# A change to a kernel

A Trainium2 kernel in Tile for eight cores. Each change is traced through the code before it is run; then its result is given, and at the end why.

## The inputs

From the reference program:

~~~python
kernel_name = 'mk_conv_attn_hybrid_d2_conv_nchw256_r2_5fb6e2'
~~~

The reference program's inputs, by name, type and shape, before any split over the cores:

~~~text
x: bfloat16 [8, 128, 32, 32]
L0_conv_bn_gamma: bfloat16 [128]
L0_conv_bn_beta: bfloat16 [128]
L0_conv_bn_mean: bfloat16 [128]
L0_conv_bn_var: bfloat16 [128]
L0_conv_dw_w: bfloat16 [128]
L0_conv_pw_w: bfloat16 [384, 128]
L0_conv_out_w: bfloat16 [128, 128]
L0_conv_out_b: bfloat16 [128]
L1_attn_w_qkv: bfloat16 [384, 128]
L1_attn_w_proj: bfloat16 [128, 128]
L1_attn_qn_w: bfloat16 [2]
L1_attn_kn_w: bfloat16 [2]
L1_ffn_Wr: bfloat16 [128, 8]
L1_ffn_br: bfloat16 [8]
L1_ffn_W1: bfloat16 [8, 128, 128]
L1_ffn_b1: bfloat16 [8, 128]
L1_ffn_g1: bfloat16 [8, 128]
L1_ffn_be1: bfloat16 [8, 128]
L1_ffn_m1: bfloat16 [8, 128]
L1_ffn_v1: bfloat16 [8, 128]
L1_ffn_W2: bfloat16 [8, 128, 128]
L1_ffn_b2: bfloat16 [8, 128]
L1_ffn_g2: bfloat16 [8, 128]
L1_ffn_be2: bfloat16 [8, 128]
L1_ffn_m2: bfloat16 [8, 128]
L1_ffn_v2: bfloat16 [8, 128]
L1_ffn_Wo: bfloat16 [8, 128, 128]
L1_ffn_bo: bfloat16 [8, 128]
~~~

## The kernel

This version passes the check below.

~~~python
from contextlib import ExitStack
import ml_dtypes
import numpy as np
from concourse import mybir
F32 = mybir.dt.float32
BF = mybir.dt.bfloat16
ALU = mybir.AluOpType
ACTF = mybir.ActivationFunctionType
AX = mybir.AxisListType
NB = 8
EARLY = 3
LANES = 5
DMAFROM = 2
GROUPS = [list(range(8))]
RING = (3, 2)
MB = 3
SAFE = 60.0
GUARD = 2
def input_shard_spec():
    return {"x": (("core_a", "core_b", "hbm"), None, None, None)}
def _consts():
    p = np.arange(128)
    ident = np.eye(128)
    qmask = ((p[:, None] % 32) // 2 == np.arange(16)[None, :]) * 1.0
    onehot = (p[:, None] // 32 == np.arange(4)[None, :]) * 1.0
    j = np.arange(64)
    m1 = (64 + j[None, :] >= p[:, None]) * 1.0
    m0 = (j[None, :] >= (p[:, None] % 64)) * 1.0
    a = np.concatenate([ident, qmask, onehot, m0, m1], axis=1)
    kt = np.arange(8)
    sel = ((p % 32)[:, None, None] == 4 * kt[None, :, None] + (p // 32)[None, None, :]) * 1.0
    pk = np.where((p >= 32) & (p < 40), p - 32, p)
    sel8 = np.broadcast_to((pk[:, None, None] == kt[None, :, None]), (128, 8, 128)) * 1.0
    return (
        a.astype(ml_dtypes.bfloat16),
        sel.reshape(128, 1024).astype(ml_dtypes.bfloat16),
        sel8.reshape(128, 1024).astype(ml_dtypes.bfloat16),
        sel8[:8].reshape(8, 1024).astype(np.float32),
    )
def kernel(tc, ins, outs):
    nc = tc.nc
    V, S, PE, G = nc.vector, nc.scalar, nc.tensor, nc.gpsimd
    ca, csel, csel8, csel8f = _consts()
    d_ca = nc.inline_tensor(ca, name="k_ca")
    d_sel = nc.inline_tensor(csel, name="k_sel")
    d_sel8 = nc.inline_tensor(csel8, name="k_sel8")
    d_sel8f = nc.inline_tensor(csel8f, name="k_sel8f")
    d_cm = nc.inline_tensor(np.triu(np.full((128, 128), -1e30), 1).astype(ml_dtypes.bfloat16), name="k_cm")
    d_r = [nc.dram_tensor("r_bounce%d" % i, [4, 32, 128], BF) for i in range(NB)]
    x = ins["x"]
    out = outs[0].rearrange("b c h w -> c b (h w)")
    with (
        tc.sbuf_pool(name="const", bufs=1) as cp,
        tc.sbuf_pool(name="work", bufs=2) as wp,
        tc.psum_pool(name="misc", bufs=1) as mp,
        ExitStack() as fast,
    ):
        turn = [0]
        slow = [False]
        e0p = fast.enter_context(tc.sbuf_pool(name="e0", bufs=6))
        ep = fast.enter_context(tc.sbuf_pool(name="eoff", bufs=5))
        sp = fast.enter_context(tc.psum_pool(name="sring", bufs=1))
        op = fast.enter_context(tc.psum_pool(name="opool", bufs=1))
        def scap():
            return RING[turn[0] % len(RING)]
        def sbank():
            n, i = scap(), turn[0] % len(RING)
            turn[0] += 1
            return sp.tile([128, n, 512], F32, tag="S%d" % i, name="S"), n
        lane = ["f"]
        def misc(shape, dt=F32):
            return mp.tile(shape, dt, tag="m" + lane[0], name="m")
        x_sb = cp.tile([128, 1024], BF, name="x_sb")
        bnp = cp.tile([128, 5], BF, name="bnp")
        pw_ld = cp.tile([128, 3, 128], BF, name="pw_ld")
        c_a = cp.tile([128, ca.shape[1]], BF, name="c_a")
        bn = [ins["L0_conv_bn_" + k].rearrange("(p o) -> p o", o=1) for k in ("var", "gamma", "beta", "mean")]
        bn.append(ins["L0_conv_dw_w"].rearrange("(p o) -> p o", o=1))
        S.dma_start(out=x_sb[:], in_=x.rearrange("b c h w -> (b c) (h w)"))
        nc.sync.dma_start(out=bnp[:, 0:1], in_=bn[0])
        G.dma_start(out=bnp[:, 1:2], in_=bn[1])
        nc.sync.dma_start(out=pw_ld[:], in_=ins["L0_conv_pw_w"].rearrange("(a p) c -> p a c", p=128))
        S.dma_start(out=bnp[:, 4:5], in_=bn[4])
        G.dma_start(out=bnp[:, 2:3], in_=bn[2])
        nc.sync.dma_start(out=c_a[:], in_=d_ca[:, :])
        S.dma_start(out=bnp[:, 3:4], in_=bn[3])
        sel = cp.tile([128, 8, 128], BF, name="sel")
        G.dma_start(out=sel[:], in_=d_sel[:, :].rearrange("p (a b) -> p a b", a=8))
        wo_ld = cp.tile([128, 2, 128], BF, name="wo_ld")
        nc.sync.dma_start(out=wo_ld[:, 0, :], in_=ins["L0_conv_out_w"][:, :])
        nc.sync.dma_start(out=wo_ld[:, 1, :], in_=ins["L1_attn_w_proj"][:, :])
        pads = cp.tile([128, 128], BF, name="pads")
        V.memset(pads[:], 0.0)
        nc.sync.dma_start(out=pads[0:1, :], in_=ins["L0_conv_out_b"].rearrange("(o p) -> o p", o=1))
        wq_ld = cp.tile([128, 3, 128], BF, name="wq_ld")
        nc.sync.dma_start(out=wq_ld[:], in_=ins["L1_attn_w_qkv"].rearrange("(a p) c -> p a c", p=128))
        sel8 = cp.tile([128, 8, 128], BF, name="sel8")
        nc.sync.dma_start(out=sel8[:], in_=d_sel8[:, :].rearrange("p (a b) -> p a b", a=8))
        qkw = cp.tile([128, 2, 2], BF, name="qkw")
        for i, k in enumerate(("qn", "kn")):
            nc.sync.dma_start(out=qkw[:, i, :], in_=ins[f"L1_attn_{k}_w"][:].partition_broadcast(128))
        wr = cp.tile([128, 8], BF, name="wr")
        nc.sync.dma_start(out=wr[:], in_=ins["L1_ffn_Wr"][:, :])
        brb = cp.tile([128, 8], BF, name="brb")
        nc.sync.dma_start(out=brb[:], in_=ins["L1_ffn_br"][:].partition_broadcast(128))
        bop = cp.tile([128, 128], BF, name="bop")
        V.memset(bop[:], 0.0)
        nc.sync.dma_start(out=bop[0:8, :], in_=ins["L1_ffn_bo"][:, :])
        sel8f = cp.tile([8, 8, 128], F32, name="sel8f")
        nc.sync.dma_start(out=sel8f[:], in_=d_sel8f[:, :].rearrange("p (a b) -> p a b", a=8))
        p8 = cp.tile([8, 10, 128], BF, name="p8")
        for i, k in enumerate(("v1", "v2", "g1", "g2", "b1", "b2", "m1", "m2", "be1", "be2")):
            nc.sync.dma_start(out=p8[:, i, :], in_=ins["L1_ffn_" + k][:, :])
        wl = []
        for k in ("W1", "W2", "Wo"):
            w = cp.tile([128, 8, 128], BF, name="ld_" + k)
            nc.sync.dma_start(out=w[:], in_=ins["L1_ffn_" + k].rearrange("e d h -> d e h"))
            wl.append(w)
        W1l, W2l, Wo = wl
        ident = c_a[:, 0:128]
        qmask = c_a[:, 128:144]
        onehot = c_a[:, 144:148]
        m0 = c_a[:, 148:212]
        m1 = c_a[:, 212:276]
        Kt = cp.tile([128, 1024], BF, name="Kt")
        V6o = cp.tile([128, 8, 64, 6], BF, name="V6o")
        V6d = [cp.tile([128, 4, 16, 6], BF, name=f"V6d{i}") for i in range(4)]
        T = cp.tile([128, 8, 128], F32, name="T")
        wTp = [cp.tile([128, 128], BF, name=f"wTp{i}") for i in range(2)]
        G.memset(V6o[:], 1.0)
        for i in range(4):
            G.memset(V6d[i][:], 0.0)
            G.memset(V6d[i][0:64, :, 0:8, 2:3], 1.0)
            G.memset(V6d[i][64:128, :, 8:16, 2:3], 1.0)
            G.memset(V6d[i][:, :, :, 5:6], 1.0)
        for i in range(2):
            G.memset(wTp[i][:], 0.0)
        eps5 = cp.tile([128, 1], F32, name="eps5")
        V.memset(eps5[:], 1e-5)
        eps6 = cp.tile([128, 1], F32, name="eps6")
        V.memset(eps6[:], 1e-6)
        eps3 = cp.tile([128, 1], F32, name="eps3")
        V.memset(eps3[:], 1e-3)
        S.preload_act_table_set("natural_log_exp_and_others")
        def rsqrt(out_ap, in_ap, eps, shape, scale=1.0):
            n = in_ap.shape[0]
            tmp = wp.tile(shape, F32, tag="rs%d%s" % (shape[1], lane[0]), name="rs")
            S.activation(tmp[0:n], in_ap, ACTF.Ln, bias=eps[0:n], scale=scale)
            S.activation(out_ap, tmp[0:n], ACTF.Exp, scale=-0.5)
        bnf = cp.tile([128, 8], F32, name="bnf")
        rsqrt(bnf[:, 0:1], bnp[:, 0:1], eps5, [128, 1])
        V.tensor_tensor(bnf[:, 1:2], bnp[:, 1:2], bnp[:, 4:5], ALU.mult)
        V.tensor_tensor(bnf[:, 2:3], bnf[:, 0:1], bnf[:, 1:2], ALU.mult)
        V.tensor_tensor(bnf[:, 3:4], bnp[:, 3:4], bnf[:, 2:3], ALU.mult)
        V.tensor_tensor(bnf[:, 4:5], bnp[:, 2:3], bnp[:, 4:5], ALU.mult)
        V.tensor_tensor(bnf[:, 5:6], bnf[:, 4:5], bnf[:, 3:4], ALU.subtract)
        xn = cp.tile([128, 1024], BF, name="xn")
        V.tensor_scalar(xn[:], x_sb[:], bnf[:, 2:3], bnf[:, 5:6], ALU.mult, ALU.add)
        pwT = cp.tile([128, 4, 3, 32], BF, name="pwT")
        tp = misc([128, 3, 128], BF)
        for a in range(3):
            PE.transpose(tp[:, a, :], pw_ld[:, a, :], ident)
        V.tensor_copy(pwT[:].rearrange("p n k c -> p (n k c)"), tp[:].rearrange("p a c -> p (a c)"))
        Q0 = cp.tile([128, 1024], BF, name="Q0")
        K0 = cp.tile([128, 1024], BF, name="K0")
        V0 = cp.tile([128, 8, 128], BF, name="V0")
        pw3 = cp.tile([128, 3, 128], BF, name="pw3")
        for kind in range(3):
            V.tensor_copy(pw3[:, kind, :].rearrange("p (n c) -> p n c", n=4), pwT[:, :, kind, :])
        for kind, dst in ((1, K0), (0, Q0)):
            ps, _ = sbank()
            for h in range(2):
                PE.matmul(ps[:, h, :], lhsT=pw3[:, kind, :], rhs=xn[:, 512 * h : 512 * h + 512], start=True, stop=True)
            (S.copy if kind == 1 else V.tensor_copy)(dst[:].rearrange("p (a b) -> p a b", a=2), ps[:, 0:2, :])
        ps, _ = sbank()
        for t in range(8):
            PE.matmul(ps[:, t // 4, 128 * (t % 4) : 128 * (t % 4) + 128], lhsT=xn[:, 128 * t : 128 * t + 128], rhs=pw3[:, 2, :], start=True, stop=True)
        S.copy(V0[:].rearrange("p (a b) c -> p a (b c)", a=2), ps[:, 0:2, :])
        wqkvT = cp.tile([128, 384], BF, name="wqkvT")
        woT = cp.tile([128, 2, 128], BF, name="woT")
        def late_weights():
            tp = misc([128, 2, 128], BF)
            for a in range(2):
                PE.transpose(tp[:, a, :], wo_ld[:, a, :], ident)
            S.copy(woT[:], tp[:])
            tp = misc([128, 3, 128], BF)
            for a in range(3):
                PE.transpose(tp[:, a, :], wq_ld[:, a, :], ident)
            S.copy(wqkvT[:], tp[:].rearrange("p a c -> p (a c)"))
        prod = cp.tile([128, 2], F32, name="qkprod")
        qmw = cp.tile([128, 16], F32, name="qmw")
        zero = cp.tile([128, 384], BF, name="zero")
        V.memset(zero[:], 0.0)
        def make_qmw():
            V.tensor_tensor(prod[:], qkw[:, 0, :], qkw[:, 1, :], ALU.mult)
            par = cp.tile([128, 2], F32, name="par")
            V.tensor_reduce(par[:], ident.rearrange("p (a d) -> p d a", d=2), AX.X, ALU.add)
            V.tensor_tensor(par[:], par[:], prod[:], ALU.mult)
            col = cp.tile([128, 1], F32, name="qcol")
            V.tensor_reduce(col[:], par[:], AX.X, ALU.add)
            V.tensor_scalar(qmw[:], qmask, col[:], float(1.0 / np.sqrt(2.0)), ALU.mult, ALU.mult)
            G.tensor_copy(qmx[:], qmw[:, :, None].to_broadcast([128, 16, 128]))
        qmx = cp.tile([128, 16, 128], BF, name="qmx")
        shc = cp.tile([128, 2, 8], F32, name="shc")
        def fold_ffn():
            sc = cp.tile([8, 2, 128], F32, name="ffsc")
            sh = cp.tile([8, 2, 128], BF, name="ffsh")
            tmp = cp.tile([8, 2, 128], F32, name="fftmp")
            rsqrt(sc[:].rearrange("p a b -> p (a b)"), p8[:, 0:2, :].rearrange("p a b -> p (a b)"), eps3, [8, 256])
            V.tensor_tensor(sc[:], sc[:], p8[:, 2:4, :], ALU.mult)
            V.tensor_tensor(tmp[:], p8[:, 4:6, :], p8[:, 6:8, :], ALU.subtract)
            V.tensor_tensor(tmp[:], tmp[:], sc[:], ALU.mult)
            V.tensor_tensor(tmp[:], tmp[:], p8[:, 8:10, :], ALU.add)
            yield
            for l, (Wl, Ws) in enumerate(((W1l, W1l), (W2l, W2l))):
                for hf in range(2):
                    yield
                    ps = misc([128, 4, 128])
                    for e in range(4):
                        PE.matmul(ps[:, e, :], lhsT=sel8f[:, 4 * hf + e, :], rhs=sc[:, l, :], start=True, stop=True)
                    V.tensor_tensor(Ws[:, 4 * hf : 4 * hf + 4, :], Wl[:, 4 * hf : 4 * hf + 4, :], ps[:], ALU.mult)
            ps = misc([128, 2, 8])
            for l in range(2):
                PE.matmul(ps[:, l, :], lhsT=tmp[:, l, :], rhs=sel8f[:, :, 0], start=True, stop=True)
            V.tensor_copy(shc[:], ps[:])
        INV = float(1.0 / np.sqrt(32.0))
        units0 = [(n, h) for h in range(2) for n in range(4)]
        E0s = {}
        def cpy(b):
            return S.copy if b < EARLY else V.tensor_copy
        def qk0(b, lo, cnt):
            q = slice(128 * b, 128 * b + 128)
            ps, _ = sbank()
            us = units0[lo : lo + cnt]
            for i in range(4):
                for u, (n, h) in enumerate(us):
                    r = slice(32 * n, 32 * n + 32)
                    kt = 4 * h + i
                    PE.matmul(ps[:, u, 128 * i : 128 * i + 128], lhsT=K0[r, 128 * kt : 128 * kt + 128], rhs=Q0[r, q], start=True, stop=True)
            return ps
        def exp0(b, lo, cnt, ps):
            if lo == 0:
                E0s[b] = e0p.tile([128, 8, 512], BF, tag="E0", name="E0")
            S.activation(E0s[b][:, lo : lo + cnt, :], ps[:, 0:cnt, :], ACTF.Exp, scale=INV)
        def L0(b, both):
            E0 = E0s[b]
            D = misc([128, 128])
            for u, (n, h) in enumerate(units0):
                for i in range(4):
                    kt = 4 * h + i
                    PE.matmul(D[:, 32 * n + 4 * kt : 32 * n + 4 * kt + 4], lhsT=E0[:, u, 128 * i : 128 * i + 128], rhs=onehot, start=True, stop=True)
            yield
            R = wp.tile([128, 128], BF, tag="R", name="R")
            with nc.allow_low_precision(reason="softmax weights are bf16"):
                V.reciprocal(R[:], D[:])
            yield
            tp = misc([128, 128], BF)
            PE.transpose(tp[:], R[:], ident)
            RT = wp.tile([128, 128], BF, tag="RT", name="RT")
            cpy(b)(RT[:], tp[:])
            yield
            if b < DMAFROM or slow[0]:
                for u, (n, h) in enumerate(units0):
                    if both:
                        lane[0] = "fm"[u % 2]
                    ps = misc([128, 512])
                    r = slice(32 * n, 32 * n + 32)
                    for i in range(4):
                        PE.matmul(ps[:, 128 * i : 128 * i + 128], lhsT=sel[r, 4 * h + i, :], rhs=RT[r, :], start=True, stop=True)
                    V.tensor_tensor(E0[:, u, :], E0[:, u, :], ps[:], ALU.mult)
                    if not both or u % 2:
                        yield
            else:
                nc.sync.dma_start(out=d_r[b].rearrange("y k q -> k y q"), in_=RT[:])
                RB = e0p.tile([128, 4, 8, 128], BF, tag="RB", name="RB", bufs=1)
                for yy in range(4):
                    nc.sync.dma_start(
                        out=RB[32 * yy : 32 * yy + 32].rearrange("p n k q -> p (n k q)"),
                        in_=d_r[b][yy].rearrange("k q -> (k q)").partition_broadcast(32),
                    )
                yield 0 if b == 2 else 8
                for h in range(2):
                    E4 = E0[:, 4 * h : 4 * h + 4, :].rearrange("p n (i q) -> p n i q", i=4)
                    V.tensor_tensor(E4, E4, RB[:, :, 4 * h : 4 * h + 4, :], ALU.mult)
                yield
            O = misc([128, 4, 32])
            for n in range(4):
                for kt in range(8):
                    PE.matmul(
                        O[:, n, :], lhsT=E0[:, 4 * (kt // 4) + n, 128 * (kt % 4) : 128 * (kt % 4) + 128], rhs=V0[:, kt, 32 * n : 32 * n + 32],
                        start=(kt == 0), stop=(kt == 7),
                    )
            Os = wp.tile([128, 128], BF, tag="Os", name="Os")
            cpy(b)(Os[:], O[:].rearrange("p n c -> p (n c)"))
            yield
            tp = misc([128, 128], BF)
            PE.transpose(tp[:], Os[:], ident)
            OTs = wp.tile([128, 128], BF, tag="OTs", name="OTs")
            cpy(b)(OTs[:], tp[:])
            yield
            return OTs
        def layernorm(src, dst, tag):
            st = wp.tile([128, 6], F32, tag="st" + tag, name="st")
            mv = wp.tile([128, 2], F32, tag="mv" + tag, name="mv")
            V.bn_stats(st[:], src)
            V.bn_aggr(mv[:], st[:])
            rstd = wp.tile([128, 1], F32, tag="rstd" + tag, name="rstd")
            rsqrt(rstd[:], mv[:, 1:2], eps5, [128, 1])
            if dst is not None:
                V.tensor_copy(dst, src)
                src = dst
            y = wp.tile([128, 128], BF, tag=tag, name="lny")
            V.tensor_scalar(y[:], src, mv[:, 0:1], rstd[:], ALU.subtract, ALU.mult)
            yield
            tp = misc([128, 128], BF)
            PE.transpose(tp[:], y[:], ident)
            yT = wp.tile([128, 128], BF, tag=tag + "T", name="lnyT")
            V.tensor_copy(yT[:], tp[:])
            yield
            return yT
        Qms, sts = {}, {}
        def prep(b, OTs):
            q = slice(128 * b, 128 * b + 128)
            t = misc([128, 128])
            PE.matmul(t[:], lhsT=x_sb[:, q], rhs=ident, start=True, stop=False)
            PE.matmul(t[:], lhsT=sel8[:, 0, :], rhs=pads[:], start=False, stop=False)
            PE.matmul(t[:], lhsT=OTs[:], rhs=woT[:, 0, :], start=False, stop=True)
            yT = yield from layernorm(t[:], T[:, b, :], "ln1")
            qkv = misc([128, 512])
            PE.matmul(qkv[:, 0:384], lhsT=yT[:], rhs=wqkvT[:], start=True, stop=True)
            ydup = wp.tile([128, 2, 64], BF, tag="ydup", name="ydup")
            G.tensor_copy(ydup[:], yT[:, None, 0:64].to_broadcast([128, 2, 64]))
            PE.matmul(qkv[:, 384:512], lhsT=ydup[:].rearrange("p a b -> p (a b)"), rhs=wqkvT[:, 256:384], start=True, stop=True)
            yield
            qk3 = qkv[:, 0:256].rearrange("p (h d) -> p h d", d=2)
            sq = wp.tile([128, 128, 2], F32, tag="sq", name="sq")
            qks = wp.tile([128, 256], F32, tag="qks", name="qks")
            V.tensor_copy(qks[:], qkv[:, 0:256])
            qk3 = qks[:].rearrange("p (h d) -> p h d", d=2)
            vv = wp.tile([128, 2, 128], BF, tag="vv", name="vv")
            cpy(b)(vv[:], qkv[:, 256:512].rearrange("p (a b) -> p a b", a=2))
            V.tensor_tensor(sq[:], qk3, qk3, ALU.mult)
            ss = wp.tile([128, 128], F32, tag="ss", name="ss")
            V.tensor_tensor(ss[:], sq[:, :, 0], sq[:, :, 1], ALU.add)
            rr = wp.tile([128, 128], F32, tag="rr", name="rr")
            rsqrt(rr[:], ss[:], eps6, [128, 128], scale=0.5)
            yield
            v4 = vv[:, 0, :].rearrange("p (h d) -> p h d", d=2)
            vd = V6d[b % 4]
            v5 = vv[:, 0, :].rearrange("p (g s d) -> p g s d", g=4, d=2)
            v6 = vv[:, 1, :].rearrange("p (g s d) -> p g s d", g=4, d=2)
            G.tensor_copy(vd[0:64, :, 0:8, 0:2], v5[0:64, :, 0:8, :])
            G.tensor_copy(vd[64:128, :, 8:16, 0:2], v6[64:128, :, 8:16, :])
            G.tensor_copy(vd[:].rearrange("p g s c -> p (g s) c")[:, :, 3:5], v4)
            G.tensor_copy(V6o[:, b, :, 0:2], v4)
            G.tensor_copy(V6o[:, b, :, 3:5], v4)
            qkn = wp.tile([128, 256], BF, tag="qkn", name="qkn")
            V.tensor_tensor(
                qkn[:].rearrange("p (h d) -> p h d", d=2), qk3, rr[:, :, None].to_broadcast([128, 128, 2]), ALU.mult
            )
            yield
            tp = misc([128, 2, 128], BF)
            PE.transpose(tp[:, 0, :], qkn[:, 0:128], ident)
            PE.transpose(tp[:, 1, :], qkn[:, 128:256], ident)
            qT = wp.tile([128, 128], BF, tag="qT", name="qT")
            V.tensor_copy(qT[:], tp[:, 0, :])
            cpy(b)(Kt[:, q], tp[:, 1, :])
            Qm = wp.tile([128, 16, 128], BF, tag="Qm", name="Qm", bufs=4)
            V.tensor_tensor(Qm[:], qT[:, None, :].to_broadcast([128, 16, 128]), qmx[:], ALU.mult)
            Qms[b] = Qm
            yield
        def front(b, both=False):
            OTs = yield from L0(b, both)
            yield from prep(b, OTs)
        ctx = {}
        def groups():
            for b in range(NB):
                a0, a1 = list(range(4)), list(range(8))
                off = [(kt, j, g) for kt in range(b) for j in range(4) for g in range(4)]
                seq = []
                cap = yield ("begin", b, None)
                while b == 1 and off:
                    us, off = off[:cap], off[cap:]
                    cap = yield ("off", b, us)
                while a0 or a1:
                    if cap == 2 and a0 or not a1:
                        us, a0 = a0[:2], a0[2:]
                        kind = "a0"
                    else:
                        us, a1 = a1[:cap], a1[cap:]
                        kind = "a1"
                    cap = yield (kind, b, us)
                while off:
                    us, off = off[:cap], off[cap:]
                    cap = yield ("off", b, us)
        def qk(kind, b, us):
            kd = 128 * b
            Qm = Qms[b]
            ps, _ = sbank()
            for i, u in enumerate(us):
                if kind == "a0":
                    r = slice(32 * u, 32 * u + 32)
                    for half in range(2):
                        PE.matmul(
                            ps[64 * half : 64 * half + 64, i, :], lhsT=Kt[r, kd : kd + 64],
                            rhs=Qm[r, 8 * half : 8 * half + 8, 0:64], start=True, stop=True,
                            tile_position=(32 * u, 64 * half), skip_group_check=True,
                        )
                elif kind == "a1":
                    g, jj = u % 4, u // 4
                    r = slice(32 * g, 32 * g + 32)
                    PE.matmul(ps[:, i, :], lhsT=Kt[r, kd : kd + 128], rhs=Qm[r, 8 * jj : 8 * jj + 8, 64:128], start=True, stop=True)
                else:
                    kt, j, g = u
                    r = slice(32 * g, 32 * g + 32)
                    PE.matmul(ps[:, i, :], lhsT=Kt[r, 128 * kt : 128 * kt + 128], rhs=Qm[r, 4 * j : 4 * j + 4, :], start=True, stop=True)
            return ps
        def begin(b):
            ctx[b] = [None, None, 0]
        def exps(kind, b, us, ps):
            n = len(us)
            if kind != "off" and ctx[b][1] is None:
                ctx[b][1] = wp.tile([128, 2, 4, 8, 128], BF, tag="Ed", name="Ed", bufs=1)
            Ed = ctx[b][1]
            if kind == "a0":
                Ea = wp.tile([128, 2, 512], BF, tag="Ea", name="Ea")
                S.activation(Ea[:, 0:n, :], ps[:, 0:n, :], ACTF.Exp)
                with tc.high_priority(offset=2000):
                    for jj in range(2):
                        V.tensor_tensor(
                            Ed[:, jj, us[0] : us[0] + n, :, 0:64].rearrange("p g s q -> p (g s) q"),
                            Ea[:, 0:n, :].rearrange("p g (s q) -> p (g s) q", q=64),
                            m0[:, None, :].to_broadcast([128, 8 * n, 64]), ALU.mult,
                        )
                return None
            if kind == "a1":
                eu = Ed[:].rearrange("p j g s q -> p (j g) s q")
                dst = eu[:, us[0] : us[0] + n, :, 64:128].rearrange("p u s q -> p (u s) q")
                S.activation(dst, ps[:, 0:n, :].rearrange("p u (s q) -> p (u s) q", q=64), ACTF.Exp)
                with tc.high_priority(offset=2000):
                    V.tensor_tensor(dst, dst, m1[:, None, :].to_broadcast([128, 8 * n, 64]), ALU.mult)
                return None
            E = ep.tile([128, 3, 512], BF, tag="E", name="E")
            S.activation(E[:, 0:n, :], ps[:, 0:n, :], ACTF.Exp)
            return E
        def zero_o(b):
            o = op.tile([128, 64, 6], F32, tag="o", name="o")
            PE.matmul(o[:].rearrange("p h c -> p (h c)"), lhsT=zero[:, 0:128], rhs=zero[:], start=True, stop=False, skip_group_check=True)
            ctx[b][0] = o
        def pvs(kind, b, us, E):
            o, Ed, _ = ctx[b]
            if kind != "off":
                ctx[b][2] += len(us)
                if ctx[b][2] == 12:
                    for s in range(16):
                        for g in range(4):
                            h = 16 * g + s
                            PE.matmul(o[:, h, :], lhsT=Ed[:, s // 8, g, s % 8, :], rhs=V6d[b % 4][:, g, s, :], start=False, stop=False, skip_group_check=True)
                return
            for i, (kt, j, g) in enumerate(us):
                for k in range(4):
                    h = 16 * g + 4 * j + k
                    PE.matmul(o[:, h, :], lhsT=E[:, i, 128 * k : 128 * k + 128], rhs=V6o[:, kt, h, :], start=False, stop=False, skip_group_check=True)
        def evac(b):
            o = ctx[b][0]
            osb = wp.tile([128, 64, 3], F32, tag="osb", name="osb", bufs=4)
            V.tensor_copy(osb[0:64], o[0:64, :, 0:3])
            (S.copy if b == NB - 1 else V.tensor_copy)(osb[64:128], o[64:128, :, 3:6])
            return osb
        def last_experts(lT, lga):
            h = [[wp.tile([128, 4, 128], BF, tag="lh%d%d" % (l, i), name="lh", bufs=1) for i in range(2)] for l in range(2)]
            def layer(l):
                for i in range(2):
                    ps, _ = sbank()
                    for e in range(4):
                        ee = 4 * i + e
                        PE.matmul(
                            ps[:, 0, 128 * e : 128 * e + 128], lhsT=(W2l if l else W1l)[:, ee, :],
                            rhs=(h[0][i][:, e, :] if l else lT[:]), start=True, stop=True,
                        )
                    yield ps
            def act(l, i, ps):
                for e in range(4):
                    ee = 4 * i + e
                    z = ps[:, 0, 128 * e : 128 * e + 128]
                    if i == 0:
                        V.tensor_scalar(h[l][i][:, e, :], z, shc[:, l, ee : ee + 1], 0.0, ALU.add, ALU.max)
                    else:
                        S.activation(h[l][i][:, e, :], z, ACTF.Relu, bias=shc[:, l, ee : ee + 1])
            p1 = list(layer(0))
            act(0, 0, p1[0])
            act(0, 1, p1[1])
            gs = wp.tile([128, 8], F32, tag="gs", name="gs")
            V.tensor_reduce(gs[:], lga[:].rearrange("p r e -> p e r"), AX.X, ALU.add)
            V.scalar_tensor_tensor(gs[:], gs[:], 0.125, brb[:], ALU.mult, ALU.add)
            gm = wp.tile([128, 4], F32, tag="gm", name="gm")
            V.tensor_reduce(gm[:, 0:1], gs[:], AX.X, ALU.max, negate=True)
            ge = wp.tile([128, 8], F32, tag="ge", name="ge")
            S.activation(ge[:], gs[:], ACTF.Exp, bias=gm[:, 0:1])
            p2 = list(layer(1))
            V.tensor_reduce(gm[:, 1:2], ge[:], AX.X, ALU.add)
            V.reciprocal(gm[:, 2:3], gm[:, 1:2])
            gw = wp.tile([128, 8], BF, tag="gw", name="gw")
            V.tensor_scalar(gw[:], ge[:], gm[:, 2:3], None, ALU.mult)
            lane[0] = "f"
            tp = misc([128, 128], BF)
            PE.transpose(tp[0:8, :], gw[:], ident)
            wT = wTp[(NB - 1) % 2]
            V.tensor_copy(wT[0:8, :], tp[0:8, :])
            act(1, 0, p2[0])
            act(1, 1, p2[1])
            for i in range(2):
                lane[0] = "mf"[i]
                pw = misc([128, 4, 128])
                for e in range(4):
                    PE.matmul(pw[:, e, :], lhsT=sel8[:, 4 * i + e, :], rhs=wT[:], start=True, stop=True)
                V.tensor_tensor(h[1][i][:], h[1][i][:], pw[:], ALU.mult)
            return wT, h[1]
        def mid(b, osb):
            rc = wp.tile([128, 64], F32, tag="rc", name="rc")
            V.reciprocal(rc[:], osb[:, :, 2])
            y = wp.tile([128, 64, 2], BF, tag="y", name="y")
            V.tensor_tensor(y[:], osb[:, :, 0:2], rc[:, :, None].to_broadcast([128, 64, 2]), ALU.mult)
            yield
            tp = misc([128, 128], BF)
            PE.transpose(tp[:], y[:].rearrange("p h d -> p (h d)"), ident)
            yT = wp.tile([128, 128], BF, tag="yT", name="yT")
            V.tensor_copy(yT[:], tp[:])
            pr = misc([128, 128])
            PE.matmul(pr[:], lhsT=yT[:], rhs=woT[:, 1, :], start=True, stop=True)
            V.tensor_tensor(T[:, b, :], T[:, b, :], pr[:], ALU.add)
            yield
            t2b = wp.tile([128, 128], BF, tag="t2b", name="t2b", bufs=3)
            G.tensor_copy(t2b[:], T[:, b, :])
            lT = yield from layernorm(T[:, b, :], None, "ln2")
            lg = misc([128, 8])
            PE.matmul(lg[:], lhsT=lT[:], rhs=wr[:], start=True, stop=True)
            carry = b == GUARD and not slow[0]
            ne = 9 if carry else 8
            lgs = wp.tile([128, ne], F32, tag="lgs%d" % ne, name="lgs", bufs=1 if carry else 2)
            V.tensor_copy(lgs[:, 0:8], lg[:])
            if carry:
                V.tensor_copy(lgs[:, 8:9], okc[:, 4:5])
            lga = wp.tile([128, 8, ne], F32, tag="lga%d" % ne, name="lga", bufs=1 if carry else 2)
            with tc.collective(replica_groups=GROUPS, shared_outs=[lga[:]], sems=1, stream="lg") as cc:
                inc = cc.remote_dma_broadcast_einops(lga[:], lgs[:], remote_sem=cc.sems[0], repeat="R p f -> S p R f")
                cc.wait_inc(cc.sems[0], inc, acquire=[lga[:]])
            yield
            if b == NB - 1 and not slow[0]:
                with tc.manual_schedule(engines={mybir.EngineType.PE, mybir.EngineType.DVE, mybir.EngineType.Activation}):
                    wT, h2 = last_experts(lT, lga)
            else:
                h1 = wp.tile([128, 8, 128], BF, tag="h1", name="h1", bufs=1)
                h2 = wp.tile([128, 8, 128], BF, tag="h2", name="h2", bufs=1)
                for l, (Ws, src, dst) in enumerate(((W1l, None, h1), (W2l, h1, h2))):
                    for hf in range(2):
                        ps = misc([128, 4, 128])
                        for e in range(4):
                            ee = 4 * hf + e
                            PE.matmul(ps[:, e, :], lhsT=Ws[:, ee, :], rhs=(lT[:] if src is None else src[:, ee, :]), start=True, stop=True)
                        for e in range(4):
                            ee = 4 * hf + e
                            V.tensor_scalar(dst[:, ee, :], ps[:, e, :], shc[:, l, ee : ee + 1], 0.0, ALU.add, ALU.max)
                        yield
                gs = wp.tile([128, 8], F32, tag="gs", name="gs")
                V.tensor_reduce(gs[:], lga[:, :, 0:8].rearrange("p r e -> p e r"), AX.X, ALU.add)
                if carry:
                    okm = cp.tile([128, 2], F32, name="okm")
                    V.tensor_reduce(okm[:, 0:1], lga[:, :, 8], AX.X, ALU.min)
                    V.tensor_scalar(okm[:, 1:2], okm[:, 0:1], -1.0, 1.0, ALU.mult, ALU.add)
                    V.tensor_copy(badi[:], okm[:, 1:2])
                V.scalar_tensor_tensor(gs[:], gs[:], 0.125, brb[:], ALU.mult, ALU.add)
                gm = wp.tile([128, 4], F32, tag="gm", name="gm")
                V.tensor_reduce(gm[:, 0:1], gs[:], AX.X, ALU.max, negate=True)
                ge = wp.tile([128, 8], F32, tag="ge", name="ge")
                S.activation(ge[:], gs[:], ACTF.Exp, bias=gm[:, 0:1])
                yield
                V.tensor_reduce(gm[:, 1:2], ge[:], AX.X, ALU.add)
                V.reciprocal(gm[:, 2:3], gm[:, 1:2])
                gw = wp.tile([128, 8], BF, tag="gw", name="gw")
                V.tensor_scalar(gw[:], ge[:], gm[:, 2:3], None, ALU.mult)
                tp = misc([128, 128], BF)
                PE.transpose(tp[0:8, :], gw[:], ident)
                wT = wTp[b % 2]
                V.tensor_copy(wT[0:8, :], tp[0:8, :])
                yield
                for hf in range(2):
                    ps = misc([128, 4, 128])
                    for e in range(4):
                        PE.matmul(ps[:, e, :], lhsT=sel8[:, 4 * hf + e, :], rhs=wT[:], start=True, stop=True)
                    V.tensor_tensor(h2[:, 4 * hf : 4 * hf + 4, :], h2[:, 4 * hf : 4 * hf + 4, :], ps[:], ALU.mult)
                    yield
            ps = misc([128, 128])
            PE.matmul(ps[:], lhsT=t2b[:], rhs=ident, start=True, stop=False)
            PE.matmul(ps[:], lhsT=bop[:], rhs=wT[:], start=False, stop=False)
            for e in range(8):
                PE.matmul(ps[:], lhsT=Wo[:, e, :], rhs=(h2[e // 4][:, e % 4, :] if b == NB - 1 and not slow[0] else h2[:, e, :]), start=False, stop=(e == 7))
            fin = wp.tile([128, 128], BF, tag="fin", name="fin")
            V.tensor_copy(fin[:], ps[:])
            fa = wp.tile([128, 8, 128], BF, tag="fa", name="fa")
            with tc.collective(replica_groups=GROUPS, shared_outs=[fa[:]], sems=1, stream="fin") as cc:
                inc = cc.remote_dma_broadcast_einops(fa[:], fin[:], remote_sem=cc.sems[0], repeat="R p f -> S p R f")
                cc.wait_inc(cc.sems[0], inc, acquire=[fa[:]])
            nc.sync.dma_start(out=out[:, :, 128 * b : 128 * b + 128], in_=fa[:])
            yield
        okc = cp.tile([128, 8], F32, name="okc")
        badi = cp.tile([128, 1], mybir.dt.int32, name="badi")
        def bounds():
            am = wp.tile([128, 3], F32, tag="am", name="am", bufs=1)
            V.tensor_reduce(am[:, 0:1], Q0[:], AX.X, ALU.max, apply_absolute_value=True)
            yield
            V.tensor_reduce(am[:, 1:2], K0[:], AX.X, ALU.max, apply_absolute_value=True)
            V.tensor_tensor(am[:, 2:3], am[:, 0:1], am[:, 1:2], ALU.mult)
            av = wp.tile([128, 128], BF, tag="av", name="av", bufs=1)
            V.tensor_copy(av[:], am[:, 2:3].to_broadcast([128, 128]))
            ps = misc([128, 4])
            PE.matmul(ps[:], lhsT=av[:], rhs=onehot, start=True, stop=True)
            V.tensor_scalar(okc[:, 0:4], ps[:], INV, SAFE, ALU.mult, ALU.is_le)
            V.tensor_reduce(okc[:, 7:8], prod[:], AX.X, ALU.max, apply_absolute_value=True)
            V.tensor_scalar(okc[:, 5:6], okc[:, 7:8], float(np.sqrt(2.0)), SAFE, ALU.mult, ALU.is_le)
            V.tensor_reduce(okc[:, 6:7], okc[:, 0:4], AX.X, ALU.min)
            V.tensor_tensor(okc[:, 4:5], okc[:, 6:7], okc[:, 5:6], ALU.min)
            yield
        def safe_path(zp, zs, zo):
            cm = zp.tile([128, 128], BF, tag="cm", name="cm", bufs=1)
            nc.sync.dma_start(out=cm[:], in_=d_cm[:, :])
            def scores0(b):
                q = slice(128 * b, 128 * b + 128)
                mx = zp.tile([128, 4, 2, 16], BF, tag="mx", name="mx")
                for lo in range(0, 8, 3):
                    ps = zs.tile([128, 3, 512], F32, tag="zs", name="zs")
                    for i, (n, h) in enumerate(units0[lo : lo + 3]):
                        r = slice(32 * n, 32 * n + 32)
                        PE.matmul(ps[:, i, :], lhsT=Q0[r, q], rhs=K0[r, 512 * h : 512 * h + 512], start=True, stop=True)
                    for i, (n, h) in enumerate(units0[lo : lo + 3]):
                        V.tensor_reduce(mx[:, n, h, :], ps[:, i, :].rearrange("p (y x) -> p y x", x=32), AX.X, ALU.max)
                tp = misc([128, 128], BF)
                PE.transpose(tp[:], mx[:].rearrange("p n h y -> p (n h y)"), ident)
                mT = zp.tile([128, 128], BF, tag="mT", name="mT")
                V.tensor_scalar(mT[:], tp[:], -1.0, None, ALU.mult)
                E0s[b] = E0 = zp.tile([128, 8, 512], BF, tag="zE0", name="zE0")
                for lo in range(0, 8, 3):
                    ps = zs.tile([128, 3, 512], F32, tag="zs", name="zs")
                    us = units0[lo : lo + 3]
                    for i in range(4):
                        for u, (n, h) in enumerate(us):
                            r = slice(32 * n, 32 * n + 32)
                            kt = 4 * h + i
                            o = ps[:, u, 128 * i : 128 * i + 128]
                            PE.matmul(o, lhsT=K0[r, 128 * kt : 128 * kt + 128], rhs=Q0[r, q], start=True, stop=False, skip_group_check=True)
                            PE.matmul(o, lhsT=sel[r, kt, :], rhs=mT[r, :], start=False, stop=True, skip_group_check=True)
                    S.activation(E0[:, lo : lo + len(us), :], ps[:, 0 : len(us), :], ACTF.Exp, scale=INV)
            def attend(b):
                nk = 128 * b + 128
                Qm = Qms[b]
                o = zo.tile([128, 64, 3], F32, tag="zo", name="zo")
                for h in range(64):
                    g, j = h // 16, h % 16
                    r = slice(32 * g, 32 * g + 32)
                    ps = zs.tile([128, 3, 512], F32, tag="zs", name="zs")
                    sc = ps[:].rearrange("p a k -> p (a k)")
                    for c in range(0, nk, 512):
                        e = min(nk, c + 512)
                        PE.matmul(sc[:, c:e], lhsT=Qm[r, j, :], rhs=Kt[r, c:e], start=True, stop=True)
                    V.tensor_tensor(sc[:, nk - 128 : nk], sc[:, nk - 128 : nk], cm[:], ALU.add)
                    nm = zp.tile([128, 1], F32, tag="nm", name="nm")
                    V.tensor_reduce(nm[:], sc[:, 0:nk], AX.X, ALU.max, negate=True)
                    P = zp.tile([128, 1024], BF, tag="zP", name="zP")
                    S.activation(P[:, 0:nk], sc[:, 0:nk], ACTF.Exp, bias=nm[:])
                    tp = zo.tile([128, 8, 128], BF, tag="zt", name="zt")
                    for kt in range(b + 1):
                        PE.transpose(tp[:, kt, :], P[:, 128 * kt : 128 * kt + 128], ident)
                    PT = zp.tile([128, 8, 128], BF, tag="zPT", name="zPT")
                    V.tensor_copy(PT[:, 0 : b + 1, :], tp[:, 0 : b + 1, :])
                    for kt in range(b + 1):
                        PE.matmul(o[:, h, :], lhsT=PT[:, kt, :], rhs=V6o[:, kt, h, 0:3], start=(kt == 0), stop=(kt == b))
                osb = wp.tile([128, 64, 3], F32, tag="osb", name="osb", bufs=4)
                V.tensor_copy(osb[:], o[:])
                return osb
            for b in range(NB):
                lane[0] = "f"
                scores0(b)
                for _ in front(b, False):
                    pass
                osb = attend(b)
                lane[0] = "m"
                for _ in mid(b, osb):
                    pass
        gi = [0]
        fq = {}
        mq = []
        cur = [0]
        def adv(it):
            it[1] = max(1, it[1] - 1)
            try:
                next(it[0])
                return True
            except StopIteration:
                return False
        def adv_f(b):
            lane[0] = "fm"[b % 2] if b < LANES else "f"
            it = fq[b]
            it[1] = max(1, it[1] - 1)
            try:
                it[2] = gi[0] + (next(it[0]) or 0)
            except StopIteration:
                del fq[b]
        def run_f(b):
            while b in fq:
                adv_f(b)
        def step_m():
            lane[0] = "m"
            if mq and not adv(mq[0]):
                mq.pop(0)
            return bool(mq)
        def run_m():
            while step_m():
                pass
        def step_f():
            for b in sorted(fq)[: 2 if min(fq, default=NB) < 4 else 1]:
                if gi[0] >= fq[b][2]:
                    adv_f(b)
        FS, MS = 14, 16
        mq.append([fold_ffn(), 6, "fold"])
        mq.append([bounds(), 2, "bounds"])
        l0q = [b for b in range(NB)]
        def l0_exps(b):
            lo = 0
            while lo < 8:
                cnt = min(scap(), 8 - lo)
                with tc.high_priority(offset=4000):
                    ps = qk0(b, lo, cnt)
                exp0(b, lo, cnt, ps)
                lo += cnt
            fq[b] = [front(b, b == 0), FS, 0]
            l0q.remove(b)
        l0_exps(0)
        late_weights()
        l0_exps(1)
        make_qmw()
        for b in (0, 1, 0, 1, 0, 1, 0, 0, 0, 0):
            adv_f(b)
        while 0 in fq or 1 in fq:
            for b in (0, 1):
                if b in fq:
                    adv_f(b)
        for b in range(2, 6):
            l0_exps(b)
            if b == 2:
                for _ in range(4):
                    adv_f(2)
        stream = groups()
        pend = []
        hist = []
        total = {b: 5 + (16 * b * 2 + 4) // 5 for b in range(NB)}
        left = [sum(total.values())]
        started, over = [False], [False]
        l0_wait, gap = [], [0]
        def fill():
            while not over[0] and len(pend) < 2:
                if l0_wait and gap[0] >= 1:
                    gap[0] = 0
                    b, lo = l0_wait[0]
                    cnt = min(scap(), 8 - lo)
                    with tc.high_priority(offset=4000):
                        ps = qk0(b, lo, cnt)
                    pend.append(("L0", b, (lo, cnt), ps))
                    l0_wait[0][1] += cnt
                    if l0_wait[0][1] >= 8:
                        l0_wait.pop(0)
                    continue
                gap[0] += 1
                try:
                    kind, b, us = stream.send(scap()) if started[0] else next(stream)
                    started[0] = True
                    if kind == "begin":
                        run_f(b)
                        begin(b)
                        if b + 6 < NB:
                            l0_wait.append([b + 6, 0])
                        continue
                except StopIteration:
                    over[0] = True
                    break
                with tc.high_priority(offset=4000):
                    ps = qk(kind, b, us)
                pend.append((kind, b, us, ps))
        def flush(hist):
            for k2, b2, us2, E2 in hist:
                if ctx[b2][0] is None:
                    if b2 > 0:
                        finish(b2 - 1)
                    zero_o(b2)
                pvs(k2, b2, us2, E2)
        def finish(b):
            with tc.high_priority(offset=4000):
                osb = evac(b)
            mq.append([mid(b, osb), MS, "m%d" % b])
        fill()
        seen = -1
        bad = []
        while pend:
            kind, b, us, ps = pend.pop(0)
            if kind == "L0":
                exp0(b, us[0], us[1], ps)
                if us[0] + us[1] == 8:
                    fq[b] = [front(b, b == 0), FS, 0]
                fill()
                continue
            if b != seen:
                seen, bleft = b, total[b]
                if b == NB - 1:
                    while any(it[2] == "m%d" % GUARD for it in mq):
                        step_m()
                    bad.append(nc.values_load(badi[0:1, 0:1], min_val=0, max_val=1))
            cur[0] = b
            E = exps(kind, b, us, ps)
            fill()
            flush(hist)
            hist = [(kind, b, us, E)]
            urgent = sum(it[1] for k, it in fq.items() if k <= b + 2)
            todo = sum(it[1] for it in mq) + MS * max(0, 6 - b)
            n = -(-urgent * 4 // (3 * max(1, bleft)))
            if b <= 2:
                n = max(n, 4)
            m = max(1, -(-todo // max(1, left[0] - 4)))
            bleft -= 1
            gi[0] += 1
            left[0] -= 1
            for _ in range(n):
                step_f()
            for _ in range(m if b >= 2 else 0):
                step_m()
        flush(hist)
        finish(NB - 1)
        run_m()
        fast.close()
        slow[0] = True
        with tc.If(bad[0] > 0):
            with (
                tc.sbuf_pool(name="zsb", bufs=2) as zp,
                tc.psum_pool(name="zsc", bufs=1) as zs,
                tc.psum_pool(name="zout", bufs=1) as zo,
            ):
                safe_path(zp, zs, zo)
~~~

## The check

Each version is built for the chip and then run in the instruction-level simulator with its race detector on. The run must end, and the outputs must be finite and agree with the reference within bounds. A version can fail by a data race, a semaphore race, a deadlock, NaN or inf, wrong values, a read of memory that it has not written, or a refusal by the build. The simulator fills memory that was never written with NaN and refuses most reads of bytes that still belong to an earlier tile. Tile gives a tile its slot at its first write; tiles of one tag take their slots in the order in which the code first writes them, while other ready work may be reordered; a deadlock over slots is found when the kernel is built.

## Change 1, to the kernel above

~~~diff
--- before.py
+++ after.py
@@ -231,12 +231,11 @@
         def qk0(b, lo, cnt):
             q = slice(128 * b, 128 * b + 128)
             ps, _ = sbank()
-            us = units0[lo : lo + cnt]
-            for i in range(4):
-                for u, (n, h) in enumerate(us):
+            for u in range(cnt):
+                kt = lo + u
+                for n in range(4):
                     r = slice(32 * n, 32 * n + 32)
-                    kt = 4 * h + i
-                    PE.matmul(ps[:, u, 128 * i : 128 * i + 128], lhsT=K0[r, 128 * kt : 128 * kt + 128], rhs=Q0[r, q], start=True, stop=True)
+                    PE.matmul(ps[:, u, 128 * n : 128 * n + 128], lhsT=K0[r, 128 * kt : 128 * kt + 128], rhs=Q0[r, q], start=True, stop=True)
             return ps
         def exp0(b, lo, cnt, ps):
             if lo == 0:
@@ -245,10 +244,9 @@
         def L0(b, both):
             E0 = E0s[b]
             D = misc([128, 128])
-            for u, (n, h) in enumerate(units0):
-                for i in range(4):
-                    kt = 4 * h + i
-                    PE.matmul(D[:, 32 * n + 4 * kt : 32 * n + 4 * kt + 4], lhsT=E0[:, u, 128 * i : 128 * i + 128], rhs=onehot, start=True, stop=True)
+            for kt in range(8):
+                for n in range(4):
+                    PE.matmul(D[:, 32 * n + 4 * kt : 32 * n + 4 * kt + 4], lhsT=E0[:, kt, 128 * n : 128 * n + 128], rhs=onehot, start=True, stop=True)
             yield
             R = wp.tile([128, 128], BF, tag="R", name="R")
             with nc.allow_low_precision(reason="softmax weights are bf16"):
@@ -260,15 +258,15 @@
             cpy(b)(RT[:], tp[:])
             yield
             if b < DMAFROM or slow[0]:
-                for u, (n, h) in enumerate(units0):
+                for kt in range(8):
                     if both:
-                        lane[0] = "fm"[u % 2]
+                        lane[0] = "fm"[kt % 2]
                     ps = misc([128, 512])
-                    r = slice(32 * n, 32 * n + 32)
-                    for i in range(4):
-                        PE.matmul(ps[:, 128 * i : 128 * i + 128], lhsT=sel[r, 4 * h + i, :], rhs=RT[r, :], start=True, stop=True)
-                    V.tensor_tensor(E0[:, u, :], E0[:, u, :], ps[:], ALU.mult)
-                    if not both or u % 2:
+                    for n in range(4):
+                        r = slice(32 * n, 32 * n + 32)
+                        PE.matmul(ps[:, 128 * n : 128 * n + 128], lhsT=sel[r, kt, :], rhs=RT[r, :], start=True, stop=True)
+                    V.tensor_tensor(E0[:, kt, :], E0[:, kt, :], ps[:], ALU.mult)
+                    if not both or kt % 2:
                         yield
             else:
                 nc.sync.dma_start(out=d_r[b].rearrange("y k q -> k y q"), in_=RT[:])
@@ -278,16 +276,16 @@
                         out=RB[32 * yy : 32 * yy + 32].rearrange("p n k q -> p (n k q)"),
                         in_=d_r[b][yy].rearrange("k q -> (k q)").partition_broadcast(32),
                     )
-                yield 0 if b == 2 else 8
+                yield 8 if b == 2 else 8
                 for h in range(2):
-                    E4 = E0[:, 4 * h : 4 * h + 4, :].rearrange("p n (i q) -> p n i q", i=4)
+                    E4 = E0[:, 4 * h : 4 * h + 4, :].rearrange("p i (n q) -> p n i q", n=4)
                     V.tensor_tensor(E4, E4, RB[:, :, 4 * h : 4 * h + 4, :], ALU.mult)
                 yield
             O = misc([128, 4, 32])
             for n in range(4):
                 for kt in range(8):
                     PE.matmul(
-                        O[:, n, :], lhsT=E0[:, 4 * (kt // 4) + n, 128 * (kt % 4) : 128 * (kt % 4) + 128], rhs=V0[:, kt, 32 * n : 32 * n + 32],
+                        O[:, n, :], lhsT=E0[:, kt, 128 * n : 128 * n + 128], rhs=V0[:, kt, 32 * n : 32 * n + 32],
                         start=(kt == 0), stop=(kt == 7),
                     )
             Os = wp.tile([128, 128], BF, tag="Os", name="Os")
@@ -641,15 +639,15 @@
                 E0s[b] = E0 = zp.tile([128, 8, 512], BF, tag="zE0", name="zE0")
                 for lo in range(0, 8, 3):
                     ps = zs.tile([128, 3, 512], F32, tag="zs", name="zs")
-                    us = units0[lo : lo + 3]
-                    for i in range(4):
-                        for u, (n, h) in enumerate(us):
+                    cnt = min(3, 8 - lo)
+                    for u in range(cnt):
+                        kt = lo + u
+                        for n in range(4):
                             r = slice(32 * n, 32 * n + 32)
-                            kt = 4 * h + i
-                            o = ps[:, u, 128 * i : 128 * i + 128]
+                            o = ps[:, u, 128 * n : 128 * n + 128]
                             PE.matmul(o, lhsT=K0[r, 128 * kt : 128 * kt + 128], rhs=Q0[r, q], start=True, stop=False, skip_group_check=True)
                             PE.matmul(o, lhsT=sel[r, kt, :], rhs=mT[r, :], start=False, stop=True, skip_group_check=True)
-                    S.activation(E0[:, lo : lo + len(us), :], ps[:, 0 : len(us), :], ACTF.Exp, scale=INV)
+                    S.activation(E0[:, lo : lo + cnt, :], ps[:, 0:cnt, :], ACTF.Exp, scale=INV)
             def attend(b):
                 nk = 128 * b + 128
                 Qm = Qms[b]
@@ -747,7 +745,7 @@
         for b in range(2, 6):
             l0_exps(b)
             if b == 2:
-                for _ in range(4):
+                for _ in range(0):
                     adv_f(2)
         stream = groups()
         pend = []
~~~

### Trace

1. The hunks, in order.
   - `qk0`: loop order and placement change. Bank `u` of an `S0`/`S1` tile now holds one key tile `kt = lo + u`, and column block `n` holds head `n`.
   - `L0`, sums: `D` is built from `E0[:, kt, 128*n:...]`; tag `mf`/`mm`.
   - `L0`, PE normalisation: one `misc` bank per `kt`, filled by `sel[r, kt, :]` and `RT[r, :]` for four values of `n`.
   - `L0`, DMA normalisation: `yield 8` also for b = 2, and the `E4` view becomes `p i (n q) -> p n i q`.
   - `O`: `lhsT=E0[:, kt, 128*n:...]`.
   - Safe path: same re-layout in the `zs` tile, with `mT` accumulation.
   - Prologue: `range(0)`, so `adv_f(2)` is no longer called there.

2. Does the new layout agree between producer and readers? `qk0` puts (kt, n) at bank `u = kt - lo`, columns 128n to 128n+127. `exp0` copies banks 0..cnt-1 into `E0[:, lo:lo+cnt, :]`, so `E0[:, kt, 128n:128n+128]` holds (kt, n). `D` reads that block and writes column 32n + 4kt, as before. First trip kt=0, n=0: columns 0..3. Middle kt=4, n=2: columns 80..83. Last kt=7, n=3: columns 124..127. All 128 columns are written once, and `O` reads the same blocks against `V0[:, kt, 32n:...]`. The values agree.

3. Do the chunks cover all of kt? Before `l0_exps(0)`, `sbank` was called three times (K0, Q0, V0), so `turn` is 3. Then `scap()` gives 2 (kt 0,1, tag S1), 3 (kt 2,3,4, S0), 2 (kt 5,6, S1), and 3 cut to 1 by `min(scap(), 8 - lo)` (kt 7, S0). Eight key tiles in total, nothing past the tile's banks. Each bank gets 4 × 128 = 512 fp32, exactly 2 KiB.

4. Does the DMA branch still match? RB is `[128, 4, 8, 128]` in (n, k, q). For half h, `E0[:, 4h:4h+4, :]` viewed as `p n i q` names (kt = 4h+i, n, q), and `RB[:, :, 4h:4h+4, :]` names (n, 4h+i, q). Shapes are [128, 4, 4, 128] on both sides. With h=1, i=3, n=2 both name kt=7, head 2. The view is a permutation of free dimensions only, so the partition stays in dim 0.

5. Which array rows and banks do the `qk0` matmuls use now? `r = slice(32 * n, 32 * n + 32)` gives K=32 operands starting at partitions 0, 32, 64, 96. These are four row tiles of the TensorE. The output is `ps[:, u, 128 * n : 128 * n + 128]`: all 128 partitions, and `u` is fixed through the inner loop. First trip u=0: n=0 to columns 0..127, n=1 to 128..255, n=2 to 256..383, n=3 to 384..511, all in bank 0 of the S1 tile. The columns are disjoint, but the bank and all four quadrants are common.

6. Was that so before? The old loop was `for i` outside and `for u, (n, h)` inside, writing `ps[:, u, 128*i:...]`. There `u` fixed the pair (n, h), so each bank took its four writes from one row tile only, and neighbouring matmuls with different rows went to different banks. With lo=0, cnt=2: bank 0 took n=0 only, bank 1 took n=1 only. The property "one row tile per bank" held then and is gone now.

7. Does something order the four writes? The inner loop has nothing between `PE.matmul` calls: no read, no copy, no tile change. They are one engine's instructions on one tile. The Trainium skill's page "TensorE: Matmul & The Clock Gate" says matmuls on distinct row groups run concurrently, starting about 4 ns apart, while completing in order. Completion order does not keep the writes apart in time: each streams 128 columns. The page "PSUM — Partial Sum Buffer" says different row tiles may not access one bank at the same time, that software has to synchronise them, and that such writes into one bank × quadrant raise a collision error at four or more fp32 columns per matmul. Here there are 128.

8. Could Tile's own dependency tracking insert the wait? Its bank-level tracking serialises two different engines within a tensor; two TensorE instructions get queue order only, and writes from different row tiles into one bank are the stated exception. The kernel's own code is shaped around this: `pads` and `bop` are zero-padded to 128 rows, and `sel8` and `wTp` span 128 rows, so that accumulating matmuls into one bank use full-height operands. `qk` for "a0", "a1" and "off" also gives each bank `i` a single row slice. The suspicion stands: bank conflict at the first `qk0`.

9. The PE normalisation loop for b = 0, 1. `ps = misc([128, 512])` is one bank. For kt=0 the four matmuls use `sel[0:32]`, `sel[32:64]`, `sel[64:96]`, `sel[96:128]` and write columns 0, 128, 256, 384 of that one bank. Formerly `r` was fixed per `ps`. This is a second instance, later in the run. Its values are right: `sel[r, kt, :]` picks row 4kt + p//32 of `RT[r]`, which is 1/D at 32n + 4kt + y.

10. Safe path. For one `u`, n=0 issues two matmuls on rows 0..31 into bank u, then n=1 on rows 32..63 into the same bank. This is a third instance, under `tc.If(bad[0] > 0)`, so with ordinary inputs it may not execute. Also `start=True` for n=1 clears written bits of the whole bank, but block n=0 has had its accumulation issued already and columns are disjoint, so no sum is lost by order.

11. Does `yield 8` for b = 2 or `range(0)` upset slots? RB has `bufs=1`. `step_f` advances the two smallest while the minimum is below 4, so b=3 can write RB while b=2 waits to trace its two multiplies. Those multiplies need only RB of b=2, whose DMAs come earlier, so nothing they wait on sits behind RB of b=3. The same reasoning would cover the pair 3 and 4. `begin` for b=2 calls `run_f(2)`, which finishes the front before `Qms[2]` is read. No cycle appears.

12. Is anything unwritten? `E0` blocks are all written by step 3, `D` by step 2, and RB's four `yy` slices cover 128 partitions. No.

13. Weighing. The arithmetic and coverage are consistent, and slots and shapes fit. The one fault is that row tiles at 0, 32, 64 and 96 write one PSUM bank back to back with nothing between them. It occurs in the very first `qk0(0, 0, 2)`, unconditionally, and again in the normalisation of b = 0 and 1. The forecast is a race reported as a PSUM bank conflict between TensorE writes; the residual doubt is whether the detector covers two writes of the same engine.

Verdict before the run: it fails with a data race (chance of passing: 10 in 100).

### Result

The version failed with a data race.

~~~text
concourse.bass_interp.WorkerRaceCondition: Worker process crashed during simulation: 1 (exit code 1), 2 (exit code 1), 3 (exit code 1), 4 (exit code 1), 5 (exit code 1), 6 (exit code 1), 7 (exit code 1), 8 (exit code 1)
Worker 1 raised bass_rust.PsumBankConflict: PSUM bank conflict (core 0): PE WRITE(S_255) and the earlier PE WRITE(S_255) both use PSUM bank 5, partitions 0-31, and nothing orders them: the earlier instruction is PE instruction #44 and engine PE is only synchronized with PE instructions through #20. PSUM collision: two Tensor Engine matmuls from different row tiles (stationary operands at SBUF partitions 0 and 32, tiling mode 32x128) write the same PSUM bank quadrant (partitions 0-127 and 0-127) without ordering. The PE array runs different row tiles of one tiling mode concurrently; on trn2 thi [cut]
Prior Instruction I-256 :  PE Matmult wait:S[DVE_88]>=18 out=[dt.float32@S_255_set:[[1024, 128], [1, 128]]] in=[dt.bfloat16@Q0_220_set:[[1024, 32], [1, 128]], dt.bfloat16@K0_221_set:[[1024, 32], [1, 128]]] start_tensor_calc=True stop_tensor_calc=True tile_size=(32, 128) tile_position=(0, 0) ldweights=False  layer=timed_kernel
Current Instruction I-257 :  PE Matmult out=[dt.float32@S_255_set+128:[[1024, 128], [1, 128]]] in=[dt.bfloat16@Q0_220_set+32768:[[1024, 32], [1, 128]], dt.bfloat16@K0_221_set+32768:[[1024, 32], [1, 128]]] start_tensor_calc=True stop_tensor_calc=True tile_size=(32, 128) tile_position=(32, 0) ldweights=False  layer=timed_kernel
Prior Instruction Traceback:
File "kernel.py", line 735, in kernel
l0_exps(0)
File "kernel.py", line 730, in l0_exps
ps = qk0(b, lo, cnt)
File "kernel.py", line 238, in qk0
PE.matmul(ps[:, u, 128 * n : 128 * n + 128], lhsT=K0[r, 128 * kt : 128 * kt + 128], rhs=Q0[r, q], start=True, stop=True)
Curre
~~~

## Trying a fix

Steps 5 to 7 found it: `S_255`, bank 5, I-256 at `tile_position=(0, 0)` and I-257 at `(32, 0)`, from `qk0` through `l0_exps(0)`. Steps 9 and 10 name two more sites. All three need full-height matmuls, with head-masked `rhs`, to keep the key-tile layout.

~~~diff
--- before.py
+++ after.py
@@ -229,12 +229,19 @@
         def cpy(b):
             return S.copy if b < EARLY else V.tensor_copy
+        def spread(src, tag):
+            z = wp.tile([128, 4, 128], BF, tag=tag, name="hz")
+            V.tensor_tensor(
+                z[:], src[:, None, :].to_broadcast([128, 4, 128]), onehot[:, :, None].to_broadcast([128, 4, 128]), ALU.mult
+            )
+            return z
+        Qzs = {}
         def qk0(b, lo, cnt):
             q = slice(128 * b, 128 * b + 128)
+            if lo == 0:
+                Qzs[b] = spread(Q0[:, q], "Qz")
             ps, _ = sbank()
             for u in range(cnt):
                 kt = lo + u
-                for n in range(4):
-                    r = slice(32 * n, 32 * n + 32)
-                    PE.matmul(ps[:, u, 128 * n : 128 * n + 128], lhsT=K0[r, 128 * kt : 128 * kt + 128], rhs=Q0[r, q], start=True, stop=True)
+                PE.matmul(ps[:, u, :], lhsT=K0[:, 128 * kt : 128 * kt + 128], rhs=Qzs[b][:], start=True, stop=True)
             return ps
         def exp0(b, lo, cnt, ps):
@@ -259,11 +266,10 @@
             yield
             if b < DMAFROM or slow[0]:
+                RTz = spread(RT[:], "RTz")
                 for kt in range(8):
                     if both:
                         lane[0] = "fm"[kt % 2]
                     ps = misc([128, 512])
-                    for n in range(4):
-                        r = slice(32 * n, 32 * n + 32)
-                        PE.matmul(ps[:, 128 * n : 128 * n + 128], lhsT=sel[r, kt, :], rhs=RT[r, :], start=True, stop=True)
+                    PE.matmul(ps[:], lhsT=sel[:, kt, :], rhs=RTz[:], start=True, stop=True)
                     V.tensor_tensor(E0[:, kt, :], E0[:, kt, :], ps[:], ALU.mult)
                     if not both or kt % 2:
@@ -637,4 +643,6 @@
                 mT = zp.tile([128, 128], BF, tag="mT", name="mT")
                 V.tensor_scalar(mT[:], tp[:], -1.0, None, ALU.mult)
+                Qz = spread(Q0[:, q], "Qz")
+                mTz = spread(mT[:], "RTz")
                 E0s[b] = E0 = zp.tile([128, 8, 512], BF, tag="zE0", name="zE0")
                 for lo in range(0, 8, 3):
@@ -643,9 +651,7 @@
                     for u in range(cnt):
                         kt = lo + u
-                        for n in range(4):
-                            r = slice(32 * n, 32 * n + 32)
-                            o = ps[:, u, 128 * n : 128 * n + 128]
-                            PE.matmul(o, lhsT=K0[r, 128 * kt : 128 * kt + 128], rhs=Q0[r, q], start=True, stop=False, skip_group_check=True)
-                            PE.matmul(o, lhsT=sel[r, kt, :], rhs=mT[r, :], start=False, stop=True, skip_group_check=True)
+                        o = ps[:, u, :]
+                        PE.matmul(o, lhsT=K0[:, 128 * kt : 128 * kt + 128], rhs=Qz[:], start=True, stop=False, skip_group_check=True)
+                        PE.matmul(o, lhsT=sel[:, kt, :], rhs=mTz[:], start=False, stop=True, skip_group_check=True)
                     S.activation(E0[:, lo : lo + cnt, :], ps[:, 0:cnt, :], ACTF.Exp, scale=INV)
             def attend(b):
~~~

Each affected bank now gets full-height matmuls only. The `onehot` mask leaves one head per 128-column block, and the other rows add zeros, so each product keeps its value. `Qz` and `RTz` take 4 KiB per partition, which a count puts within SBUF. Two buffers cover the interleaved fronts 0 and 1. The remaining risks are that space total and an order fault from `yield 8` and `range(0)` that the early stop hid. Chance of passing: 80 in 100.

The patched version passed the check.

The run confirms that full-height matmuls clear the conflict and that slots and space fit; the patched version was not run on a chip. It cures the fault in the key-tile layout, giving up the row tiles' overlap and adding masks. Neither the safe-path hunk nor the normalisation hunk is proven alone. "need full-height matmuls" is too strong: a wait would also do. "full-height matmuls only" is false beyond these tiles: `qk` still writes `sbank()` banks from 32-row tiles, with one row slice for each bank of a tile, which is allowed.

## Why change 1 failed

The rule is on the Trainium skill's PSUM page: different row tiles may not write one bank quadrant at the same time, and software must order them. Disjoint columns do not help, and Tile gives TensorE pairs queue order only. Before the change each bank of a tile held one (n, h), so one row tile. On a chip the skill measured error 1004 at four or more fp32 columns per matmul; each matmul here wrote 128.

The trace in hindsight. The forecast was right, and steps 5 to 7 decided it. The ring recount holds (2 + 3 + 2 + 1 = 8 key tiles), as do the 128 columns of `D`.

The remark in step 8 that the kernel is "shaped around this" is an inference from the padding.

The message settles step 13's doubt: the detector does report two writes of PE. The failing version was built and crashed only during simulation, and a deadlock over slots is found at the build, so step 11's finding of no slot cycle also stands. The patched version keeps `yield 8` and `range(0)` and passes. Step 11's words that the multiplies "need only RB of b=2" are too narrow: `V.tensor_tensor(E4, E4, RB[:, :, 4 * h : 4 * h + 4, :], ALU.mult)` also reads E0 of b = 2, which `l0_exps(2)` writes earlier, so the conclusion does not change.

The further conflicts named in steps 9 and 10 were not shown by a run of their own. The patched version has neither: one full-height matmul with a masked `rhs` fills each normalisation bank, and two fill each safe-path bank.

To carry over. When a re-layout changes which index selects the PSUM bank, list the start partitions of the matmul operands that write each bank: matmuls from different row tiles of one tiling mode (here K=32 slices at 0, 32, 64 and 96) with nothing ordering them must not write one bank quadrant, even at disjoint columns.
